# Completion signalling of the TensorE layers in the edge loop (both hidden layers, the weight layer, the near and far segment sums)

A Trainium2 kernel in raw Bass, reviewed for correctness before it was run.

## The reference

~~~python
import numpy as np
import jax
import jax.numpy as jnp
def _softmax(x, axis=-1):
    return jax.nn.softmax(x, axis=axis)
def _gelu(x):
    return jax.nn.gelu(x, approximate=True)
def _silu(x):
    return jax.nn.silu(x)
def _sigmoid(x):
    return jax.nn.sigmoid(x)
def _layernorm(x, axis=-1, eps=1e-05):
    m = jnp.mean(x, axis=axis, keepdims=True)
    v = jnp.var(x, axis=axis, keepdims=True)
    return (x - m) / jnp.sqrt(v + eps)
def _scatter_add(tgt, idx, src, axis=0):
    return tgt.at[idx].add(src)
def _segment_sum(src, seg, n):
    return jax.ops.segment_sum(src, seg, n)
kernel_name = 'mk_gnn_preln_d1_gnn_r8_450712'
def setup_inputs(seed: int=0):
    np.random.seed(seed)
    _w = jnp.asarray
    def _rec_inputs():
        import jax
        import jax.numpy as jnp
        _gk = jax.random.key(seed)
        x = -0.000202 + 1 * jax.random.normal(jax.random.fold_in(_gk, 1), (12500, 128), jnp.float32)
        src = jax.random.randint(jax.random.fold_in(_gk, 2), (200000,), 0, 12500, jnp.int32)
        dst = jnp.minimum((12500 * jax.random.uniform(jax.random.fold_in(_gk, 3), (200000,)) ** 2.0).astype(jnp.int32), 99999)
        _o = jnp.argsort(dst, stable=True)
        src = src[_o]
        dst = dst[_o]
        edge_attr_4 = -0.0005303 + 1.00001 * jax.random.normal(jax.random.fold_in(_gk, 12), (200000, 4), jnp.float32)
        edge_weight = jax.random.uniform(jax.random.fold_in(_gk, 13), (200000,), jnp.float32, 0.0, 5.99999)
        node_vec1 = jax.random.uniform(jax.random.fold_in(_gk, 14), (12500, 1), jnp.float32, 0.0, 1)
        return (x, src, dst, edge_attr_4, edge_weight, node_vec1)
    x, src, dst, edge_attr_4, edge_weight, node_vec1 = _rec_inputs()
    def _L0_gnn_setup():
        import jax, jax.numpy as jnp
        import numpy as np
        N_NODES = 6250
        N_EDGES = 62500
        MUL = 32
        NUM_RBF = 8
        CUTOFF = 6.0
        def _forward(node_input, node_attr, edge_sh_attr, edge_scalar_distances, edge_src, edge_dst, sc_ws, sc_wv, lin1_ws, lin1_wv, fc_w1, fc_w2, fc_w3, lin2_ws, lin2_wv, alpha_w):
            N = node_input.shape[0]
            dt = node_input.dtype
            d = edge_scalar_distances[:, None]
            freqs = jnp.arange(1, NUM_RBF + 1, dtype=dt) * (jnp.pi / CUTOFF)
            fd = d * freqs
            small = jnp.abs(fd) < 1e-06
            safe_fd = jnp.where(small, jnp.ones_like(fd), fd)
            rbf = jnp.where(small, jnp.ones_like(fd), jnp.sin(safe_fd) / safe_fd)
            cut = (d <= CUTOFF).astype(dt) * (0.5 * (jnp.cos(jnp.pi * d / CUTOFF) + 1.0))
            rbf = cut * rbf
            h = jax.nn.silu(rbf @ fc_w1 / jnp.sqrt(jnp.asarray(NUM_RBF, dt)))
            h = jax.nn.silu(h @ fc_w2 / jnp.sqrt(jnp.asarray(64.0, dt)))
            weight = h @ fc_w3 / jnp.sqrt(jnp.asarray(64.0, dt))
            w00, w01, w10, w11 = jnp.split(weight, 4, axis=1)
            x_s = node_input[:, :MUL]
            x_v = node_input[:, MUL:].reshape(N, MUL, 3)
            a = node_attr
            def fctp(xs, xv, ws, wv, n_in):
                inv = 1.0 / jnp.sqrt(jnp.asarray(n_in, dt))
                s = xs @ ws * a * inv
                v = jnp.einsum('nim,io->nom', xv, wv) * a[:, :, None] * inv
                return (s, v)
            sc_s, sc_v = fctp(x_s, x_v, sc_ws, sc_wv, MUL)
            l1_s, l1_v = fctp(x_s, x_v, lin1_ws, lin1_wv, MUL)
            gs = l1_s[edge_src]
            gv = l1_v[edge_src]
            sh0 = edge_sh_attr[:, 0:1]
            sh1 = edge_sh_attr[:, 1:4]
            o00 = w00 * gs * sh0
            o01 = w01[:, :, None] * gs[:, :, None] * sh1[:, None, :]
            o10 = w10[:, :, None] * gv * sh0[:, :, None]
            o11 = w11 * (jnp.einsum('ecm,em->ec', gv, sh1) / jnp.sqrt(jnp.asarray(3.0, dt)))
            msg_s = jnp.concatenate([o00, o11], axis=1)
            msg_v = jnp.concatenate([o01, o10], axis=1)
            cnt = jax.ops.segment_sum(jnp.ones((edge_dst.shape[0],), dt), edge_dst, num_segments=N)
            cnt = jnp.clip(cnt, 1.0)[:, None]
            agg_s = jax.ops.segment_sum(msg_s, edge_dst, num_segments=N) / cnt
            agg_v = jax.ops.segment_sum(msg_v, edge_dst, num_segments=N) / cnt[:, :, None]
            inv2 = 1.0 / jnp.sqrt(jnp.asarray(2 * MUL, dt))
            l2_s = agg_s @ lin2_ws * a * inv2
            l2_v = jnp.einsum('nim,io->nom', agg_v, lin2_wv) * a[:, :, None] * inv2
            alpha = jnp.tanh(agg_s @ alpha_w * a * inv2)
            out_s = sc_s + alpha * l2_s
            out_v = sc_v + alpha[:, :, None] * l2_v
            return jnp.concatenate([out_s, out_v.reshape(N, 3 * MUL)], axis=1)
        key = jax.random.key(seed)
        ks = jax.random.split(key, 16)
        f = jnp.float32
        return {'node_input': jax.random.normal(ks[0], (N_NODES, 4 * MUL), dtype=f), 'node_attr': jnp.ones((N_NODES, 1), dtype=f), 'edge_sh_attr': jax.random.normal(ks[1], (N_EDGES, 4), dtype=f), 'edge_scalar_distances': jax.random.uniform(ks[2], (N_EDGES,), dtype=f, minval=0.1, maxval=CUTOFF), 'edge_src': jax.random.randint(ks[3], (N_EDGES,), 0, N_NODES, dtype=jnp.int32), 'edge_dst': jax.random.randint(ks[4], (N_EDGES,), 0, N_NODES, dtype=jnp.int32), 'sc_ws': jax.random.normal(ks[5], (MUL, MUL), dtype=f), 'sc_wv': jax.random.normal(ks[6], (MUL, MUL), dtype=f), 'lin1_ws': jax.random.normal(ks[7], (MUL, MUL), dtype=f), 'lin1_wv': jax.random.normal(ks[8], (MUL, MUL), dtype=f), 'fc_w1': jax.random.normal(ks[9], (NUM_RBF, 64), dtype=f), 'fc_w2': jax.random.normal(ks[10], (64, 64), dtype=f), 'fc_w3': jax.random.normal(ks[11], (64, 4 * MUL), dtype=f), 'lin2_ws': jax.random.normal(ks[12], (2 * MUL, MUL), dtype=f), 'lin2_wv': jax.random.normal(ks[13], (2 * MUL, MUL), dtype=f), 'alpha_w': jax.random.normal(ks[14], (2 * MUL, 1), dtype=f) * 0.1}
    _L0_gnn_all = _L0_gnn_setup()
    _L0_gnn_in = {k: v for k, v in _L0_gnn_all.items() if k in ('sc_ws', 'sc_wv', 'lin1_ws', 'lin1_wv', 'fc_w1', 'fc_w2', 'fc_w3', 'lin2_ws', 'lin2_wv', 'alpha_w')}
    del _L0_gnn_all
    return {'x': x, 'src': src, 'dst': dst, 'edge_attr_4': edge_attr_4, 'edge_weight': edge_weight, 'node_vec1': node_vec1, 'L0_gnn_sc_ws': _L0_gnn_in['sc_ws'], 'L0_gnn_sc_wv': _L0_gnn_in['sc_wv'], 'L0_gnn_lin1_ws': _L0_gnn_in['lin1_ws'], 'L0_gnn_lin1_wv': _L0_gnn_in['lin1_wv'], 'L0_gnn_fc_w1': _L0_gnn_in['fc_w1'], 'L0_gnn_fc_w2': _L0_gnn_in['fc_w2'], 'L0_gnn_fc_w3': _L0_gnn_in['fc_w3'], 'L0_gnn_lin2_ws': _L0_gnn_in['lin2_ws'], 'L0_gnn_lin2_wv': _L0_gnn_in['lin2_wv'], 'L0_gnn_alpha_w': _L0_gnn_in['alpha_w']}
def reference(x, src, dst, edge_attr_4, edge_weight, node_vec1, L0_gnn_sc_ws, L0_gnn_sc_wv, L0_gnn_lin1_ws, L0_gnn_lin1_wv, L0_gnn_fc_w1, L0_gnn_fc_w2, L0_gnn_fc_w3, L0_gnn_lin2_ws, L0_gnn_lin2_wv, L0_gnn_alpha_w):
    import jax
    import jax.numpy as jnp
    def _L0_gnn_ref(node_input, node_attr, edge_sh_attr, edge_scalar_distances, edge_src, edge_dst, sc_ws, sc_wv, lin1_ws, lin1_wv, fc_w1, fc_w2, fc_w3, lin2_ws, lin2_wv, alpha_w):
        import jax, jax.numpy as jnp
        import numpy as np
        N_NODES = 6250
        N_EDGES = 62500
        MUL = 32
        NUM_RBF = 8
        CUTOFF = 6.0
        def _forward(node_input, node_attr, edge_sh_attr, edge_scalar_distances, edge_src, edge_dst, sc_ws, sc_wv, lin1_ws, lin1_wv, fc_w1, fc_w2, fc_w3, lin2_ws, lin2_wv, alpha_w):
            N = node_input.shape[0]
            dt = node_input.dtype
            d = edge_scalar_distances[:, None]
            freqs = jnp.arange(1, NUM_RBF + 1, dtype=dt) * (jnp.pi / CUTOFF)
            fd = d * freqs
            small = jnp.abs(fd) < 1e-06
            safe_fd = jnp.where(small, jnp.ones_like(fd), fd)
            rbf = jnp.where(small, jnp.ones_like(fd), jnp.sin(safe_fd) / safe_fd)
            cut = (d <= CUTOFF).astype(dt) * (0.5 * (jnp.cos(jnp.pi * d / CUTOFF) + 1.0))
            rbf = cut * rbf
            h = jax.nn.silu(rbf @ fc_w1 / jnp.sqrt(jnp.asarray(NUM_RBF, dt)))
            h = jax.nn.silu(h @ fc_w2 / jnp.sqrt(jnp.asarray(64.0, dt)))
            weight = h @ fc_w3 / jnp.sqrt(jnp.asarray(64.0, dt))
            w00, w01, w10, w11 = jnp.split(weight, 4, axis=1)
            x_s = node_input[:, :MUL]
            x_v = node_input[:, MUL:].reshape(N, MUL, 3)
            a = node_attr
            def fctp(xs, xv, ws, wv, n_in):
                inv = 1.0 / jnp.sqrt(jnp.asarray(n_in, dt))
                s = xs @ ws * a * inv
                v = jnp.einsum('nim,io->nom', xv, wv) * a[:, :, None] * inv
                return (s, v)
            sc_s, sc_v = fctp(x_s, x_v, sc_ws, sc_wv, MUL)
            l1_s, l1_v = fctp(x_s, x_v, lin1_ws, lin1_wv, MUL)
            gs = l1_s[edge_src]
            gv = l1_v[edge_src]
            sh0 = edge_sh_attr[:, 0:1]
            sh1 = edge_sh_attr[:, 1:4]
            o00 = w00 * gs * sh0
            o01 = w01[:, :, None] * gs[:, :, None] * sh1[:, None, :]
            o10 = w10[:, :, None] * gv * sh0[:, :, None]
            o11 = w11 * (jnp.einsum('ecm,em->ec', gv, sh1) / jnp.sqrt(jnp.asarray(3.0, dt)))
            msg_s = jnp.concatenate([o00, o11], axis=1)
            msg_v = jnp.concatenate([o01, o10], axis=1)
            cnt = jax.ops.segment_sum(jnp.ones((edge_dst.shape[0],), dt), edge_dst, num_segments=N)
            cnt = jnp.clip(cnt, 1.0)[:, None]
            agg_s = jax.ops.segment_sum(msg_s, edge_dst, num_segments=N) / cnt
            agg_v = jax.ops.segment_sum(msg_v, edge_dst, num_segments=N) / cnt[:, :, None]
            inv2 = 1.0 / jnp.sqrt(jnp.asarray(2 * MUL, dt))
            l2_s = agg_s @ lin2_ws * a * inv2
            l2_v = jnp.einsum('nim,io->nom', agg_v, lin2_wv) * a[:, :, None] * inv2
            alpha = jnp.tanh(agg_s @ alpha_w * a * inv2)
            out_s = sc_s + alpha * l2_s
            out_v = sc_v + alpha[:, :, None] * l2_v
            return jnp.concatenate([out_s, out_v.reshape(N, 3 * MUL)], axis=1)
        return _forward(node_input, node_attr, edge_sh_attr, edge_scalar_distances, edge_src, edge_dst, sc_ws, sc_wv, lin1_ws, lin1_wv, fc_w1, fc_w2, fc_w3, lin2_ws, lin2_wv, alpha_w)
    h = jnp.maximum(_layernorm(x, axis=-1), 0.0)
    x = x + _L0_gnn_ref(h, node_vec1, edge_attr_4, edge_weight, src, dst, L0_gnn_sc_ws, L0_gnn_sc_wv, L0_gnn_lin1_ws, L0_gnn_lin1_wv, L0_gnn_fc_w1, L0_gnn_fc_w2, L0_gnn_fc_w3, L0_gnn_lin2_ws, L0_gnn_lin2_wv, L0_gnn_alpha_w)
    return x
_drawn_inputs = setup_inputs
def setup_inputs(seed=0):
    import zlib
    import numpy as np
    out = dict(_drawn_inputs(seed))
    spreads = {}
    factors = {}
    for name, (base, spread) in spreads.items():
        noise = np.random.default_rng([zlib.crc32(name.encode()), seed]).standard_normal(out[name].shape)
        drawn = base * np.exp(spread * noise) if base else spread * noise
        out[name] = jnp.asarray(drawn.astype(out[name].dtype))
    for name, factor in factors.items():
        out[name] = (out[name] * factor).astype(out[name].dtype)
    return out
~~~

## The kernel before

This version passed the check below.

Parts that the change does not touch are left out, as marked.

~~~python
from contextlib import ExitStack
from dataclasses import dataclass
import numpy as np
import concourse.bass as bass
from concourse import mybir
F32 = mybir.dt.float32
I32 = mybir.dt.int32
ALU = mybir.AluOpType
ACT = mybir.ActivationFunctionType
AX_X = mybir.AxisListType.X
P = 128
NODES, DIM = 12500, 128
EDGES = 200000
MUL, RBF, HID = 32, 8, 64
CUTOFF = 6.0
EPS = 1e-5
TILES = 6
GROUP = TILES * P
SLOTS = 4
QUAD = SLOTS * GROUP
ITERS = EDGES // QUAD
assert EDGES - ITERS * QUAD <= GROUP
SEGS = 16
SEG = QUAD // SEGS
UNIT = 2 * SEG
UNITS = QUAD // (2 * UNIT)
EDGES_PAD = (ITERS + 2) * QUAD
GROUPS = (ITERS + 1) * SLOTS
OFFSET = [u * GROUP for u in range(SLOTS)]
PAIRS = TILES // 2
META = 5 * TILES
HALVES = 2
NEAR = P // HALVES
HALF_GROUP = GROUP // HALVES
assert HALF_GROUP == UNIT == PAIRS * P
NO_NODE = 1 << 20
RING = 3
NBLK = -(-NODES // P)
NB = 4
STEPS = NBLK // NB
REST = NBLK - STEPS * NB
REST_ROWS = [min(P, NODES - (STEPS * NB + j) * P) for j in range(REST)]
MSG = 8 * MUL
assert REST == 2 and NB == 4
assert STEPS % RING == 0 and (ITERS - 2 - STEPS) % RING == 0 and NB == 2 * REST
COUNT, COLS = MSG, MSG + 1
ALPHA, L2 = 0, 1 + DIM
EARLY = 22
EARLY0 = 42
PLAIN = EARLY0 - 3 - STEPS
TAIL = NBLK - EARLY * NB
PAIR = 2
assert EARLY0 % RING == 0 and PLAIN % RING == 0 and (EARLY - 1) % RING == 0
assert EARLY0 + EARLY == ITERS - 1 and TAIL == 2 * NB + REST
LAST_ROWS = 112
assert PAIRS * LAST_ROWS >= EDGES - ITERS * QUAD and EDGES - ITERS * QUAD <= HALF_GROUP
WINDOW_STEPS = (9, 14, 19)
WIDEST_STEP = 20
SPAN = 4 * CUTOFF
TINY = 2e-5 / SPAN
FAR = 65536.0 / SPAN
ROUND = 1.5 * 2 ** 23
TURN = float(np.nextafter(np.float32(2 * np.pi), np.float32(0)))
# ... lines 64 to 79 left out
def gnn_kernel(nc, x, src, dst, sh, dist, node_vec, sc_ws, sc_wv, lin1_ws, lin1_wv,
               fc_w1, fc_w2, fc_w3, lin2_ws, lin2_wv, alpha_w, out):
    lin_table = nc.dram_tensor("lin_table", [NODES, DIM], F32, kind="Internal").ap()
    near_table = nc.dram_tensor("near_table", [GROUPS * P], F32, kind="Internal").ap()
    skip_table = nc.dram_tensor("skip_table", [NODES, DIM], F32, kind="Internal").ap()
    key_table = nc.dram_tensor("key_table", [GROUPS * GROUP], F32, kind="Internal").ap()
# ... lines 86 to 92 left out
    GB = len(group_blocks())
# ... lines 94 to 105 left out
    with ExitStack() as top:
        def sb(name, shape, dt=F32, ctx=top):
            return ctx.enter_context(nc.sbuf_tensor(name, shape, dt))
        agg = sb("agg", [P, (NBLK + 1) * COLS])
        ident = sb("ident", [P, P])
        iota1 = sb("iota1", [P, P])
        w1 = sb("w1", [P, SEGS // 2, P])
        w2 = sb("w2", [P, P])
        w3 = sb("w3", [P, 2, P])
        w_sc = sb("w_sc", [P, DIM])
        w_lin2 = sb("w_lin2", [P, 2, L2])
# ... lines 117 to 135 left out
        OB = 3
        lin_out = sb("lin_out", [P, OB, NB, DIM])
        lin_stored = [top.enter_context(nc.semaphore(f"lin_stored{b}")) for b in range(OB)]
        with ExitStack() as st:
            def s1(name, shape, dt=F32):
                return sb(name, shape, dt, st)
            def sem(name):
                return st.enter_context(nc.semaphore(name))
            XB, HB = 6, 3
# ... lines 145 to 182 left out
            psT = st.enter_context(nc.psum_tensor("psT", [P, 2, NB * P], F32))
            psN = st.enter_context(nc.psum_tensor("psN", [P, 2, NB, DIM], F32))
            psW = st.enter_context(nc.psum_tensor("psW", [P, 512], F32))
            psA = st.enter_context(nc.psum_tensor("psA", [P, 512], F32))
# ... lines 187 to 204 left out
            AGG = (NBLK + 1) * COLS
            PIECES = STEPS - 3
            WEIGHT_STEPS = STEPS - 5
# ... lines 208 to 212 left out
            with nc.Block() as block:
                @block.sync
                def _(sp):
# ... lines 216 to 227 left out
                    def weights():
                        for n in range(SEGS):
                            half, q = n // 2 % 2, n // 4 * 2 + n % 2
                            yield w1[n * RBF:(n + 1) * RBF, q, half * HID:(half + 1) * HID], fc_w1
                        for half in range(2):
                            rows = slice(half * HID, (half + 1) * HID)
                            yield w2[rows, rows], fc_w2
                            yield w3[rows, half, :], fc_w3
                        yield w_sc_m[0:MUL, 0:MUL], sc_ws
                        yield w_lin2_m[0:HID, 0, 1:1 + MUL], lin2_ws
# ... lines 238 to 300 left out
                def _(act):
                    def sqrt(m):
                        act.wait_ge(mean_ready, min(2 * m + 2, STEPS + 1))
                        cols = pair_cols(m)
                        act.activation(std[:, cols], mean_all[:, cols, 1], ACT.Sqrt, bias=eps[:, 0:1]).then_inc(std_ready, 1)
                    def copy_hT(n):
                        if n <= STEPS:
# ... lines 308 to 381 left out
                def _(dve):
# ... lines 383 to 466 left out
                    def near_turns():
                        dve.wait_ge(turns_spread, 1)
                        dve.tensor_scalar(near_end[:], psA[:, 2 * P:2 * P + 1], float(NEAR), None, ALU.mult).then_inc(place_step, 1)
                        dve.tensor_scalar(near_at[:], psA[:, 2 * P:2 * P + 1], -1.0, float(NEAR), ALU.add, ALU.mult).then_inc(place_step, 1)
                    for w in (w_lin1, w_sc_m, w1, w2, w_lin2_m, w3):
                        dve.memset(w[:], 0.0).then_inc(weights_zeroed, 1)
                    stats(0)
# ... lines 474 to 515 left out
                    dve.wait_ge(const_step, 6)
                    dve.tensor_scalar(w1[:], w1[:], per_harmonic[:, 0:1], float(-CUTOFF / (SPAN * np.pi)), ALU.mult, ALU.mult).then_inc(const_step, 1)
                    dve.tensor_scalar(w3[:], w3[:], float(HID ** -0.5), None, ALU.mult).then_inc(const_step, 1)
        passes = nc.values_load(passes_i[0:1, 0:1], min_val=1, max_val=-(-NODES // NEAR) * NBLK + 1)
        with ExitStack() as st:
            def s2(name, shape, dt=F32):
                return sb(name, shape, dt, st)
            sems = []
            def sem(name):
                sems.append(st.enter_context(nc.semaphore(name)))
# ... lines 526 to 532 left out
            lin_g = s2("lin_g", [P, SLOTS * TILES, DIM])
            dist_in = s2("dist_in", [P, RING, SEG])
            far = s2("far", [P, SEG])
            wrap = s2("wrap", [P, 1])
            back = s2("back", [P, 1])
            near_lo = s2("near_lo", [P, GB, HALVES])
            near_node_i = s2("near_node_i", [P, GB, NEAR * HALVES], I32)
            near_key = s2("near_key", [P, GB, NEAR * HALVES])
            near_sums = s2("near_sums", [P, 2, MSG + 1])
            far_hot = s2("far_hot", [P, SLOTS, P])
            near_node = far_hot[:, 0:GB, :]
            assert NEAR * HALVES == P and GB <= SLOTS
            x_in = s2("x_in", [P, NB, DIM])
            rows_in = s2("rows_in", [P, NB, DIM])
            hT_in = s2("hT_in", [P, NB * P])
            sumT = s2("sumT", [P, PAIR * MSG])
            frac = s2("frac", [P, 2, SEG])
            rbf = s2("rbf", [P, SEG])
            h1 = s2("h1", [P, 2, UNIT])
            h2 = s2("h2", [P, 2, UNIT])
            onehot = s2("onehot", [P, SLOTS, TILES, NEAR])
            lin_sh = s2("lin_sh", [P, TILES, 3, MUL])
            dot = s2("dot", [P, 2, TILES, MUL])
            lin_sh0 = s2("lin_sh0", [P, 2, TILES, DIM])
            w_s = s2("w_s", [P, TILES, MUL])
            msg = s2("msg", [P, 2, TILES, MSG + 1])
            early_l2 = s2("early_l2", [P, NB // PAIR, PAIR, L2])
            early_pre = s2("early_pre", [P, NB])
# ... lines 561 to 566 left out
            ps_skip = st.enter_context(nc.psum_tensor("ps_skip", [P, NB * P], F32))
            ps_early = ps_skip[:, 0:PAIR * L2].rearrange("p (b c) -> p b c", c=L2)
            ps_h1 = st.enter_context(nc.psum_tensor("ps_h1", [P, 512], F32))
            ps_h2 = st.enter_context(nc.psum_tensor("ps_h2", [P, 512], F32))
            ps_w = st.enter_context(nc.psum_tensor("ps_w", [P, 8 * P], F32))
            ps_near = st.enter_context(nc.psum_tensor("ps_near", [P, 512], F32))
            ps_sums = st.enter_context(nc.psum_tensor("ps_sums", [P, 512], F32))
            ps_meta = st.enter_context(nc.psum_tensor("ps_meta", [P, 512], F32))
            ps_k, ps_quot = ps_meta[:, SLOTS * META:SLOTS * META + SEG], ps_meta[:, 512 - SEG:]
            assert SLOTS * META + 2 * SEG <= 512
            def last_group(i):
                return isinstance(i, int) and i == ITERS
            def sums_bank(i):
                return ps_h1 if last_group(i) else ps_sums
            def ps_nodes(i):
                return sums_bank(i)[:, 0:COLS]
            key_step = sem("key_step")
# ... lines 584 to 599 left out
            k_ready, frac_ready, sine_ready, rbf_ready = sem("k_ready"), sem("frac_ready"), sem("sine_ready"), sem("rbf_ready")
            h1_done, h1_ready, h2_done, h2_ready = sem("h1_done"), sem("h1_ready"), sem("h2_done"), sem("h2_ready")
            w_ready, w_copied, w_read = sem("w_ready"), sem("w_copied"), sem("w_read")
            msg_ready, sums_ready = sem("msg_ready"), sem("sums_ready")
            onehot_ready, lin_sh_ready, dot_ready = sem("onehot_ready"), sem("lin_sh_ready"), sem("dot_ready")
            lin_sh0_ready, w_s_ready, o00_ready, o10_ready = (
                sem("lin_sh0_ready"), sem("w_s_ready"), sem("o00_ready"), sem("o10_ready"))
            lo_added, agg_ready, meta_ready = sem("lo_added"), sem("agg_ready"), sem("meta_ready")
            near_ready, near_copied = sem("near_ready"), sem("near_copied")
            recip_done, quot_ready = sem("recip_done"), sem("quot_ready")
            state_step, near_step, near_out, far_ready, harm_ready = sem("state_step"), sem("near_step"), sem("near_out"), sem("far_ready"), sem("harm_ready")
# ... lines 611 to 641 left out
            REST_X = 16 * REST
            SKIP_STORES = 16 * (REST + STEPS)
# ... lines 644 to 649 left out
            KEY_STEPS = HALVES
            NEAR_FIRST, NEAR_PER = GB + 3, 2
            NEAR_STEPS = [NEAR_FIRST + NEAR_PER * (b + 1) for b in range(GB)]
# ... lines 653 to 656 left out
            def message(u):
                m = msg[:, u % 2]
                vec = m[:, :, 2 * MUL:MSG].rearrange("p t (m o c) -> p t m o c", m=3, o=2)
                return m[:, :, 0:MUL], m[:, :, MUL:2 * MUL], vec[:, :, :, 0, :], vec[:, :, :, 1, :]
            def spread_m(ap):
                return ap.unsqueeze(2).to_broadcast([P, TILES, 3, MUL])
            assert [s.num for s in sems] == list(range(sems[0].num, sems[0].num + len(sems)))
            with nc.Fori(0, passes):
                nc.sync.sem_clear(range(sems[0].num, sems[0].num + len(sems)))
                nc.all_engine_barrier()
                with nc.Block() as block:
                    @block.sync
                    def _(sp):
# ... lines 670 to 679 left out
                        def load_dist(s):
                            part = dist[edges(s.i)].rearrange("(s c) -> s c", c=SEG)
                            sp.dma_start(dist_in[:, s.phase], part.unsqueeze(1).to_broadcast([SEGS, RBF, SEG])).then_inc(dist_landed[s.phase], 16)
                        def load_rest():
                            for b, rows in skip_rows(0):
# ... lines 685 to 727 left out
                        load_dist(turn_of(2))
                        def body(s, share=False, early=False, store=False):
                            if share and not isinstance(s.i, int):
                                sp.wait_ge(rows_stored, REST_X + 16 * (s.i - 1))
# ... lines 732 to 768 left out
                            sp.wait_ge(near_in[c], loads(last))
                            sp.wait_ge(dist_landed[c], loads(turn_of(ITERS + 1 - (ITERS + 1 - c) % RING)))
                        sp.wait_ge(x_landed, REST_X + 16 * STEPS)
                        for c in range(RING):
                            sp.wait_ge(early_in[c], 16 * len(range(c, EARLY, RING)))
                        sp.wait_ge(rows_stored, SKIP_STORES + 16 * EARLY)
                    @block.gpsimd
                    def _(pool):
                        def gather(s, u, first=False):
                            if not first:
                                if u == 0:
                                    pool.wait_ge(src_in[s.phase], src_loads(s))
                                pool.wait_ge(near_ready, s.i * SLOTS + u - SLOTS + 1)
                                pool.nop(nofuse=True)
                            rows = slice(0, LAST_ROWS if isinstance(s.i, int) and s.i == ITERS else P)
                            tiles = range(TILES)[held(s.i)]
                            for k, t in enumerate(tiles):
                                if not first and k == 2:
                                    pool.wait_ge(h2_done, s.i * SLOTS + u)
                                    pool.nop(nofuse=True)
                                if not first and k == 4:
                                    pool.wait_ge(sums_ready, s.i * SLOTS + u - SLOTS + 1)
                                    pool.nop(nofuse=True)
                                col = t % HALVES * PAIRS + t // HALVES
                                pool.indirect_dma_start(
                                    slot_tiles(s, u)[rows, t, :], None, lin_table,
                                    bass.IndirectOffsetOnAxis(ap=src_ix[rows, s.phase, u, col:col + 1], axis=0)).then_inc(gathered[u], 16)
                        for b in range(OB):
                            pool.wait_ge(lin_stored[b], 16 * (len(range(b, STEPS, OB)) + (REST if b == STEPS % OB else 0)))
                        for u in range(SLOTS):
                            gather(turn_of(0), u, first=True)
                        with pool.Fori(0, (ITERS - 2) // RING) as t:
                            for k in range(RING):
                                for u in range(SLOTS):
                                    gather(turn_in(t, 1, k), u)
                        for u in range(SLOTS):
                            gather(turn_of(ITERS - 1), u)
                        gather(turn_of(ITERS), 0)
                        for u in range(SLOTS):
                            pool.wait_ge(gathered[u], landed(turn_of(ITERS if u == 0 else ITERS - 1), u))
                        pool.dma_reset()
                    @block.tensor
                    def _(pe):
                        def layer1(i, k):
                            i, k = i + k // UNITS, k % UNITS
                            if k == 0:
                                pe.wait_ge(rbf_ready, i + 1)
                            at_least(pe, h1_ready, i * UNITS + k)
                            rows = slice(k * 4 * RBF, (k + 1) * 4 * RBF)
                            for part in range(2):
                                mm = pe.matmul(ps_h1[:, part * SEG:(part + 1) * SEG], w1[rows, 2 * k + part, :], rbf[rows, :],
                                               start=True, stop=True)
                            mm.then_inc(h1_done, 1)
                        def layer2(i, k, first=False):
                            i, k = i + k // UNITS, k % UNITS
                            if first:
                                pe.wait_ge(h1_ready, k + 1)
                            at_least(pe, h2_ready, i * UNITS + k)
                            pe.matmul(ps_h2[:, 0:UNIT], w2[:], h1[:, k % 2, :], start=True, stop=True).then_inc(h2_done, 1)
                        def layer3(i, u):
                            i, u = i + u // SLOTS, u % SLOTS
                            if isinstance(i, int) and (i == ITERS or (i == 0 and u == 0)):
                                pe.wait_ge(h2_ready, i * UNITS + u + 1)
                            at_least(pe, w_copied, i * SLOTS + u)
                            cols = h2[:, u % 2, :].rearrange("p (c j) -> p j c", j=PAIRS)
                            for j in range(PAIRS):
                                mm = pe.matmul(ps_w[:, 2 * j * P:(2 * j + 2) * P], cols[:, j, :], w3[:], start=True, stop=True)
                            mm.then_inc(w_ready, 1)
                        def near_layer(i, u):
                            n = i * SLOTS + u
                            pe.wait_ge(msg_ready, n + 1)
                            if isinstance(i, int) and i == ITERS:
                                pe.wait_ge(near_copied, n)
                            for j in range(PAIRS):
                                for half in range(1 if isinstance(i, int) and i == ITERS else HALVES):
                                    t = j * HALVES + half
                                    mm = pe.matmul(ps_near[half * NEAR:(half + 1) * NEAR, 0:MSG + 1], onehot[:, u, t, :], msg[:, u % 2, t, :],
                                                   start=(j == 0), stop=(j == PAIRS - 1))
                            mm.then_inc(near_ready, 1)
                        def segment_sum(i, u):
                            n = i * SLOTS + u
                            pe.wait_ge(near_copied, n + 1)
                            if not last_group(i):
                                pe.wait_ge(agg_ready, n + 1)
                            pe.matmul(ps_nodes(i), far_hot[:, u, :], near_sums[:, u % 2, :], start=True, stop=True).then_inc(sums_ready, 1)
                        def turn_early(n, k):
                            if isinstance(n, int) and n == 0 and k == 0:
                                pe.wait_ge(skip_ready, STEPS + 1)
                            else:
                                pe.wait_ge(early_kept, early_pairs(n, k))
                            for b in range(PAIR):
                                for c in range(2):
                                    mm = pe.transpose(ps_skip[:, (2 * b + c) * P:(2 * b + c + 1) * P], early_block(n, PAIR * k + b)[:, c * P:(c + 1) * P], ident[:])
                            mm.then_inc(early_turned, 1)
                        def apply_early(n, k):
                            pe.wait_ge(early_copied, early_pairs(n, k) + 1)
                            for b in range(PAIR):
                                for c in range(2):
                                    mm = pe.matmul(ps_early[:, b, :], sumT[:, (2 * b + c) * P:(2 * b + c + 1) * P], w_lin2[:, c, :], start=(c == 0), stop=(c == 1))
                            mm.then_inc(early_done, 1)
                        def turn_rows(i):
                            pe.wait_ge(centered, i + 1)
                            at_least(pe, skip_ready, i)
                            for b, rows in skip_rows(i):
                                mm = pe.transpose(ps_skip[:, b * P:b * P + rows], rows_in[0:rows, b, :], ident[0:rows, 0:rows])
                            mm.then_inc(rows_turned, 1)
                        def skip_layer(i):
                            pe.wait_ge(hT_ready, i + 1)
                            for b, rows in skip_rows(i):
                                mm = pe.matmul(ps_skip[0:rows, b * P:(b + 1) * P], hT_in[:, b * P:b * P + rows], w_sc[:], start=True, stop=True)
                            mm.then_inc(sc_done, 1)
                        layer1(0, 0)
                        layer1(0, 1)
                        layer2(0, 0, first=True)
                        layer1(0, 2)
                        layer2(0, 1, first=True)
                        layer3(0, 0)
                        def body(i, share=False, early=False, finish=False, last=False):
                            for u in range(SLOTS):
                                if share and u == 1:
                                    turn_rows(i)
                                if not last or u + 3 <= SLOTS:
                                    layer1(i, u + 3)
                                if not last or u + 2 <= SLOTS:
                                    layer2(i, u + 2)
                                layer3(i, u + 1)
                                if u > 0:
                                    segment_sum(i, u - 1)
                                elif not isinstance(i, int) or i > 0:
                                    segment_sum(i - 1, SLOTS - 1)
                                near_layer(i, u)
                                if share and u == 1:
                                    skip_layer(i)
                                if finish and u == 0:
                                    apply_early(i - 1 - EARLY0, 1)
# ... lines 904 to 921 left out
                    def _(act):
# ... lines 923 to 931 left out
                        def silu1(i, k):
                            i, k = i + k // UNITS, k % UNITS
                            act.wait_ge(h1_done, i * UNITS + k + 1)
                            act.activation(h1[:, k % 2, :], ps_h1[:, 0:UNIT], ACT.Silu,
                                           scale=float(RBF ** -0.5)).then_inc(h1_ready, 1)
                        def silu2(i, k):
                            i, k = i + k // UNITS, k % UNITS
                            act.wait_ge(h2_done, i * UNITS + k + 1)
                            act.activation(h2[:, k % 2, :], ps_h2[:, 0:UNIT], ACT.Silu,
                                           scale=float(HID ** -0.5)).then_inc(h2_ready, 1)
                        def scale_lin(s, u):
# ... lines 943 to 952 left out
                        def copy_w(i, u):
                            i, u = i + u // SLOTS, u % SLOTS
                            n = i * SLOTS + u
                            act.wait_ge(w_ready, n + 1)
                            at_least(act, w_read, n - 1)
                            act.activation(w_sb[:, u % 2, :], ps_w[:, 0:TILES * P], ACT.Copy).then_inc(w_copied, 1)
                        def copy_near(i, u):
                            n = i * SLOTS + u
                            act.wait_ge(near_ready, n + 1)
                            act.activation(near_sums[:, u % 2, :], ps_near[:, 0:MSG + 1], ACT.Copy).then_inc(near_copied, 1)
                        def center(i):
                            act.wait_ge(x_landed, REST_X + 16 * i)
# ... lines 965 to 985 left out
                        def early_tanh(n, k):
                            cols = slice(PAIR * k, PAIR * (k + 1))
                            act.wait_ge(early_pre_ready, early_pairs(n, k) + 1)
                            act.activation(early_alpha[:, cols], early_pre[:, cols], ACT.Tanh).then_inc(early_alpha_ready, 1)
                        distances(turn_of(0))
                        sines(0)
# ... lines 992 to 1000 left out
                        for u in range(2):
                            scale_lin(turn_of(0), u)
                        def body(s, share=False, early=False, finish=False, last=False):
                            i = s.i
                            n = i - EARLY0
# ... lines 1006 to 1053 left out
                    def _(dve):
                        def advance():
                            dve.tensor_scalar(near_at[:], near_at[:], float(NEAR), None, ALU.add).then_inc(state_step, 1)
                            dve.wait_ge(state_step, 1)
                            dve.tensor_tensor(wrap[:], near_at[:], near_end[:], ALU.is_ge).then_inc(state_step, 1)
# ... lines 1059 to 1070 left out
                            for b in range(GB):
                                dve.tensor_tensor(near_node[:, b, :].rearrange("p (h r) -> p h r", h=HALVES),
                                                  iota1[:, 0:NEAR].unsqueeze(1).to_broadcast([P, HALVES, NEAR]),
                                                  near_lo[:, b, :].unsqueeze(2).to_broadcast([P, HALVES, NEAR]), ALU.add).then_inc(near_step, 1)
                            dve.wait_ge(near_step, GB)
                            dve.tensor_copy(near_node_i[:], near_node).then_inc(near_step, 1)
# ... lines 1077 to 1080 left out
                        def keys(b):
                            n = group_blocks()[b][1]
                            part = near_key[0:n, b, :]
                            dve.wait_ge(near_step, NEAR_FIRST + NEAR_PER * b)
                            dve.scalar_tensor_tensor(out=part, in0=near_node[0:n, b, :], scalar=win_hi[0:n, b:b + 1], in1=part,
                                                     op0=ALU.is_lt, op1=ALU.mult).then_inc(near_step, 1)
                            dve.wait_ge(near_step, NEAR_FIRST + NEAR_PER * b + 1)
                            dve.scalar_tensor_tensor(out=part, in0=near_node[0:n, b, :], scalar=win_lo[0:n, b:b + 1], in1=part,
                                                     op0=ALU.is_ge, op1=ALU.mult).then_inc(near_step, 1)
                            if b >= 2:
                                dve.wait_ge(key_out[b - 2], 16)
                            for half in range(HALVES):
                                cols = slice(half * HALF_GROUP, (half + 1) * HALF_GROUP)
                                keys_of = key_all[0:n, b % 2, :].rearrange("g (e h) -> g h e", h=HALVES)[:, half, :]
                                dve.tensor_scalar(keys_of, dst_f[0:n, b, cols], near_lo[0:n, b, half:half + 1], None,
                                                  ALU.subtract).then_inc(key_step, 1)
                        def quotient(s):
# ... lines 1098 to 1103 left out
                            dve.scalar_tensor_tensor(out=ps_quot, in0=dist_in[:, s.phase], scalar=CUTOFF, in1=ps_quot,
                                                     op0=ALU.is_le, op1=ALU.mult).then_inc(quot_ready, 1)
                        dve.memset(msg[:, :, :, MSG:], 1.0).then_inc(agg_ready, 1)
                        advance()
                        keys(0)
# ... lines 1109 to 1123 left out
                        def basis(i):
                            dve.wait_ge(square_ready, i + 1)
                            dve.wait_ge(quot_ready, i + 1)
                            dve.scalar_tensor_tensor(out=ps_quot, in0=frac[:, 1, :], scalar=-1.0, in1=ps_quot,
                                                     op0=ALU.add, op1=ALU.mult).then_inc(cut_ready, 1)
                            at_least(dve, h1_done, i * UNITS)
                            dve.wait_ge(cut_ready, i + 1)
                            dve.tensor_tensor(rbf[:], frac[:, 0, :], ps_quot, ALU.mult).then_inc(rbf_ready, 1)
                        def products(s, u):
                            s, u = s.ahead(u // SLOTS), u % SLOTS
# ... lines 1134 to 1145 left out
                        def columns(s, u):
# ... lines 1147 to 1149 left out
                            h = held(i)
                            far = dve.tensor_scalar(far_hot[:, u, :], iota1[:], near_at_node[:, s.phase, u:u + 1], None, ALU.is_equal)
                            if isinstance(i, int) and i == ITERS:
                                far.then_inc(far_set, 1)
                                dve.wait_ge(far_set, 1)
                                far = dve.memset(far_hot[NEAR:, u, :], 0.0)
                            far.then_inc(far_ready, 1)
                            dve.wait_ge(meta_ready, n + 1)
                            dve.tensor_tensor(onehot[:, u, h], iota1[:, 0:NEAR].unsqueeze(1).to_broadcast([P, TILES, NEAR])[:, h],
                                              ps_key(u).unsqueeze(2).to_broadcast([P, TILES, NEAR])[:, h], ALU.is_equal)
                            dve.wait_ge(lin_sh_ready, n + 1)
                            dve.tensor_reduce(dot[:, u % 2, h], lin_sh[:, h].rearrange("p t m c -> p t c m"), AX_X, ALU.add).then_inc(dot_ready, 1)
                        def late(s, u):
# ... lines 1163 to 1171 left out
                            dve.wait_ge(lin_sh0_ready, n + 1)
                            at_least(dve, near_ready, n - 1)
                            dve.tensor_tensor(o10[:, h], scaled[:, h, MUL:].rearrange("p t (m c) -> p t m c", m=3), spread_m(w_part(u, 2))[:, h],
                                              ALU.mult)
# ... lines 1176 to 1189 left out
                        def early_alphas(n, k):
                            cols = slice(PAIR * k, PAIR * (k + 1))
                            dve.wait_ge(early_kept, early_pairs(n, k) + 1)
                            if k == 0:
                                dve.wait_ge(early_step, n * 3 + 3)
                            dve.tensor_tensor(early_pre[:, cols], early_l2[:, k, :, ALPHA], early_scale[:, cols], ALU.mult).then_inc(early_pre_ready, 1)
                        def finish_early(s, k):
                            n = s.i - EARLY0
                            cols = slice(PAIR * k, PAIR * (k + 1))
                            dve.wait_ge(early_alpha_ready, early_pairs(n, k) + 1)
                            dve.tensor_tensor(early_gain[:, cols], early_alpha[:, cols], early_scale[:, cols], ALU.mult).then_inc(early_gain_ready, 1)
                            if k == 0:
                                dve.wait_ge(early_in[s.phase], 16 * (s.full - EARLY0 // RING + 1))
# ... lines 1203 to 1215 left out
                        def accumulate(i, u):
                            n = i * SLOTS + u
                            g = i * SLOTS + OFFSET[u] // GROUP
                            blk = dve.value_load(blk_i[0:1, bass.ds(g, 1)], min_val=0, max_val=NBLK - 1)
                            dve.wait_ge(sums_ready, n + 1)
                            dve.wait_ge(agg_ready, n + 1)
                            for k, (part, added) in enumerate(((at_lo, lo_added), (at_hi, agg_ready))):
                                rows = agg[:, bass.ds(blk * COLS + k * COLS, COLS)]
                                dve.scalar_tensor_tensor(out=rows, in0=ps_nodes(i), scalar=part[:, bass.ds(g, 1)],
                                                         in1=rows, op0=ALU.mult, op1=ALU.add).then_inc(added, 1)
                        fractions(0)
# ... lines 1227 to 1237 left out
                        columns(turn_of(0), 1)
                        def body(s, share=False, early=False, finish=False, last=False):
                            i = s.i
                            n = i - EARLY0
# ... lines 1242 to 1277 left out
        with ExitStack() as st:
            def s3(name, shape, dt=F32):
                return sb(name, shape, dt, st)
            def sem(name):
                return st.enter_context(nc.semaphore(name))
# ... lines 1283 to 1290 left out
            result = s3("result", [P, TAIL, DIM])
            turned = s3("turned", [P, PAIRS_3, PAIR * MSG])
            ps_pair = st.enter_context(nc.psum_tensor("ps_pair", [P, PAIRS_3, 512], F32))
            at_least_one, inv_ready, scale_ready, pre_ready = sem("at_least_one"), sem("inv_ready"), sem("scale_ready"), sem("pre_ready")
# ... lines 1295 to 1302 left out
            with nc.Block() as block:
# ... lines 1304 to 1316 left out
                def _(pe):
                    for k in range(PAIRS_3):
                        for b in range(PAIR):
                            for c in range(2):
                                mm = pe.transpose(ps_pair[:, k, (2 * b + c) * P:(2 * b + c + 1) * P], whole[:, PAIR * k + b, c * P:(c + 1) * P], ident[:])
                        mm.then_inc(pair_turned, 1)
                    for k in range(PAIRS_3):
                        pe.wait_ge(copied_by_dve if k % 2 else copied_by_act, k // 2 + 1)
                        for b in range(PAIR):
                            for c in range(2):
                                mm = pe.matmul(l2_of(k)[:, b, :], turned[:, k, (2 * b + c) * P:(2 * b + c + 1) * P], w_lin2[:, c, :], start=(c == 0), stop=(c == 1))
                        mm.then_inc(pair_done, 1)
                @block.vector
                def _(dve):
# ... lines 1331 to 1363 left out
                def _(act):
# ... lines 1365 to 1367 left out
                    for k in range(PAIRS_3):
                        cols = slice(PAIR * k, PAIR * (k + 1))
                        act.wait_ge(pre_ready, k + 1)
                        act.activation(alpha[:, cols], pre[:, cols], ACT.Tanh).then_inc(alpha_ready, 1)
                    act.wait_ge(block_ready, PAIRS_3)
                    act.dma_start(rest_rows(out, 0), result[0:REST_ROWS[0], 2 * NB, :]).then_inc(out_stored, 16)
def kernel(x, src, dst, edge_attr_4, edge_weight, node_vec1, L0_gnn_sc_ws, L0_gnn_sc_wv, L0_gnn_lin1_ws, L0_gnn_lin1_wv,
# ... lines 1375 to 1386 left out
    }
    nc = bacc.Bacc("TRN2", target_bir_lowering=False, num_devices=1)
    arrays, args = {}, []
    for name, a in inputs.items():
        arrays[f"in_{name}"] = np.ascontiguousarray(a)
        args.append(nc.dram_tensor(f"in_{name}", arrays[f"in_{name}"].shape, mybir.dt.from_np(arrays[f"in_{name}"].dtype),
                                   kind="ExternalInput").ap())
    args.append(nc.dram_tensor("out_dram", (NODES, DIM), F32, kind="ExternalOutput").ap())
# ... lines 1395 to 1397 left out
~~~

## The change

In the edge loop, five TensorE stages that feed other engines no longer hang their semaphore increment on the last matmul of the stage. Each now issues its matmuls and then a separate, non-fusable drain that carries the increment of `h1_done`, `h2_done`, `w_ready`, `near_ready` or `sums_ready`. The drain lets the increment fire only once everything issued before it on TensorE has finished. Counts, waits, buffers and arithmetic stay as they were.

~~~diff
--- before.py
+++ after.py
@@ -815,43 +815,45 @@
                                 pe.wait_ge(rbf_ready, i + 1)
                             at_least(pe, h1_ready, i * UNITS + k)
                             rows = slice(k * 4 * RBF, (k + 1) * 4 * RBF)
                             for part in range(2):
-                                mm = pe.matmul(ps_h1[:, part * SEG:(part + 1) * SEG], w1[rows, 2 * k + part, :], rbf[rows, :],
+                                pe.matmul(ps_h1[:, part * SEG:(part + 1) * SEG], w1[rows, 2 * k + part, :], rbf[rows, :],
                                                start=True, stop=True)
-                            mm.then_inc(h1_done, 1)
+                            pe.drain(fusable=False).then_inc(h1_done, 1)
                         def layer2(i, k, first=False):
                             i, k = i + k // UNITS, k % UNITS
                             if first:
                                 pe.wait_ge(h1_ready, k + 1)
                             at_least(pe, h2_ready, i * UNITS + k)
-                            pe.matmul(ps_h2[:, 0:UNIT], w2[:], h1[:, k % 2, :], start=True, stop=True).then_inc(h2_done, 1)
+                            pe.matmul(ps_h2[:, 0:UNIT], w2[:], h1[:, k % 2, :], start=True, stop=True)
+                            pe.drain(fusable=False).then_inc(h2_done, 1)
                         def layer3(i, u):
                             i, u = i + u // SLOTS, u % SLOTS
                             if isinstance(i, int) and (i == ITERS or (i == 0 and u == 0)):
                                 pe.wait_ge(h2_ready, i * UNITS + u + 1)
                             at_least(pe, w_copied, i * SLOTS + u)
                             cols = h2[:, u % 2, :].rearrange("p (c j) -> p j c", j=PAIRS)
                             for j in range(PAIRS):
-                                mm = pe.matmul(ps_w[:, 2 * j * P:(2 * j + 2) * P], cols[:, j, :], w3[:], start=True, stop=True)
-                            mm.then_inc(w_ready, 1)
+                                pe.matmul(ps_w[:, 2 * j * P:(2 * j + 2) * P], cols[:, j, :], w3[:], start=True, stop=True)
+                            pe.drain(fusable=False).then_inc(w_ready, 1)
                         def near_layer(i, u):
                             n = i * SLOTS + u
                             pe.wait_ge(msg_ready, n + 1)
                             if isinstance(i, int) and i == ITERS:
                                 pe.wait_ge(near_copied, n)
                             for j in range(PAIRS):
                                 for half in range(1 if isinstance(i, int) and i == ITERS else HALVES):
                                     t = j * HALVES + half
-                                    mm = pe.matmul(ps_near[half * NEAR:(half + 1) * NEAR, 0:MSG + 1], onehot[:, u, t, :], msg[:, u % 2, t, :],
+                                    pe.matmul(ps_near[half * NEAR:(half + 1) * NEAR, 0:MSG + 1], onehot[:, u, t, :], msg[:, u % 2, t, :],
                                                    start=(j == 0), stop=(j == PAIRS - 1))
-                            mm.then_inc(near_ready, 1)
+                            pe.drain(fusable=False).then_inc(near_ready, 1)
                         def segment_sum(i, u):
                             n = i * SLOTS + u
                             pe.wait_ge(near_copied, n + 1)
                             if not last_group(i):
                                 pe.wait_ge(agg_ready, n + 1)
-                            pe.matmul(ps_nodes(i), far_hot[:, u, :], near_sums[:, u % 2, :], start=True, stop=True).then_inc(sums_ready, 1)
+                            pe.matmul(ps_nodes(i), far_hot[:, u, :], near_sums[:, u % 2, :], start=True, stop=True)
+                            pe.drain(fusable=False).then_inc(sums_ready, 1)
                         def turn_early(n, k):
                             if isinstance(n, int) and n == 0 and k == 0:
                                 pe.wait_ge(skip_ready, STEPS + 1)
                             else:
~~~

## The check

The check is the build for the chip, then a run in the instruction-level simulator with its race detector on. The run must end, and the outputs must be finite and agree with the reference within bounds. The ways it can end:

A. it passes
B. a data race: two accesses to the same memory (SBUF, PSUM or DRAM) that nothing orders, a PSUM bank conflict among them
C. a semaphore race: a wait that different increments can meet, or an increment or clear that is not ordered with a wait and can change what the wait sees
D. deadlock or hang: instructions wait on each other for ever, whether the build finds the cycle, the simulator stops, or the run times out
E. NaN or inf turns up in an output or on the way
F. wrong values: finite, but they differ from the reference by more than the check allows
G. a read of memory that was never written or still holds another tile's data, or an access out of bounds
H. the build refuses the kernel: no space, an operand or instruction that the hardware rules do not allow, or a check of the builder such as low-precision accumulation
I. the chip stops the program with an error

## The review, before the run

**Does the new increment still mean that the data is in PSUM?** This is the main risk. An increment on a trailing nop would fire once the matmul was dispatched, and every consumer would then race it. The carrier here is `pe.drain(fusable=False).then_inc(...)`. The Trainium skill's PSUM page rules out the nop and names a drain as the place for a standalone increment, because it waits until the engine is fully idle. `fusable=False` appears intended to stop the builder folding the drain into a neighbour. If the race detector follows that rule, each consumer stays ordered behind all matmuls of its stage:
- `silu1` reads `ps_h1` after `h1_done`.
- `silu2` reads `ps_h2` after `h2_done`.
- `copy_w` reads `ps_w` after `w_ready`.
- `copy_near` reads `ps_near` after `near_ready`.
- `accumulate` reads `ps_nodes(i)` after `sums_ready`.

**Counts.** QUAD is 3072, SEG 192, UNIT 384, UNITS 4, ITERS 65.
- Each helper call still increments exactly once. The drain stands outside the `part`, `j` and `half` loops, where `mm.then_inc` stood.
- `layer1` makes three calls in the prologue and four per turn. In the last turn only `u + 3 <= SLOTS` runs, giving 65·4+1 = 261 increments. The highest wait is `i * UNITS + k + 1` = 261.
- `layer2` also reaches 261 (two prologue calls). `layer3` does too (one prologue call).
- The call sites of `near_layer` and `segment_sum` are untouched, so `near_ready` and `sums_ready` keep their counts.
- In every helper shown, TensorE alone increments these five semaphores, in program order. No wait can be met by a different increment.

**Deadlock.** A drain waits only for earlier TensorE instructions, and none of those needs a later one. In the prologue, `layer1(0, 1)` waits for `h1_ready` 1. ScalarE gives that after `h1_done` 1, whose drain comes earlier in the stream. The same holds for `layer2(0, 1)` and `h2_ready`. TensorE loses overlap between layers, but no cycle is added.

**Reuse of inputs.** Consumers also use these semaphores to overwrite matmul operands.
- `basis` rewrites `rbf` after `at_least(dve, h1_done, i * UNITS)`.
- `late` rewrites `msg` after `at_least(dve, near_ready, n - 1)`.
- `gather` refills `lin_g` after a wait on `near_ready`.
- A drain covers operand reads as well as PSUM writes, and its increment comes no earlier in program order than the old one.

**Reuse of PSUM.** The guards in front of the matmuls are unchanged.
- `at_least(pe, h1_ready, ...)` guards `ps_h1`, `h2_ready` guards `ps_h2`, and `w_copied` guards `ps_w`.
- `ps_near` is protected because `segment_sum` for the previous group waits on `near_copied` before the next `near_layer`.
- `ps_sums` is protected by `agg_ready`. The last group uses `ps_h1` instead.
- `layer1` uses a different 32-row slice for each `k` in one bank. The drain separates those matmuls even more firmly than before.

**Clears between passes.** `sem_clear` at the top of the `passes` loop precedes `nc.all_engine_barrier()` and follows the end of the previous block. The drains lie inside the block, as the matmuls did, so the order of clear and increment is as before.

**Python scope.** In the five helpers every use of `mm` is gone with its assignment. `turn_early`, `apply_early`, `turn_rows` and `skip_layer` keep their own `mm`. No name is left dangling.

**Shapes and numerics.** Operands, the `start`/`stop` flags and the summation order are identical. `ps_h1` takes 2·192 columns. `ps_w` is written at 0:256, 256:512 and 512:768, none of which crosses a bank. The near sums take 257 columns. No new read of unwritten memory appears.

**Least trusted place.** It is the pair of lines formed by `pe.matmul(...)` and the drain after it. Everything depends on the builder accepting `fusable=False` with an increment and on the detector crediting a drain with completion of earlier matmuls. The Tile notes describe loop and tail barriers as drain plus semaphores, so a detector that ignored drains could hardly order blocks. That leaves only a small doubt.

Chances: A 0.78, B 0.09, C 0.02, D 0.03, E 0.01, F 0.01, G 0.01, H 0.04, I 0.01.

Forecast: A.

## The result

The version passed the check. It also gave the right result on a Trainium2 chip.

## Which parts matter

Each of these was run through the same check:

- the change without its part at lines 827 to 827 (from `pe.matmul(ps_h2[:, 0:UNIT], w2[:], h1[:, k % 2, :], start=True, stop=T`) of the kernel before: passed the check
- the change without its part at lines 835 to 836 (from `mm = pe.matmul(ps_w[:, 2 * j * P:(2 * j + 2) * P], cols[:, j, :], w3[:`) of the kernel before: passed the check
- the change without its part at lines 853 to 853 (from `pe.matmul(ps_nodes(i), far_hot[:, u, :], near_sums[:, u % 2, :], start`) of the kernel before: passed the check

## Why

**The increment on the drain.** Each of the five stages now ends in a line such as `pe.drain(fusable=False).then_inc(h1_done, 1)`. The Trainium skill's PSUM page rejects a trailing nop as a completion signal and accepts a drain, because a drain waits until the engine is idle. So `silu1`, `silu2`, `copy_w`, `copy_near` and `accumulate` still read PSUM only after the matmuls of their stage have written it. A nop in the drain's place would be the unsafe sequence that page describes (not run here).

**Counts.** The drain stands outside the `part`, `j` and `half` loops, exactly where `mm.then_inc` stood.
- QUAD is 3072, so ITERS is 65 and UNITS is 4.
- `layer1` is called three times in the prologue, four times in each of turns 0 to 63 and twice in the last turn, which makes 261. `silu1` waits for `i * UNITS + k + 1`, and at i = 65, k = 0 that is also 261.
- This takes the calls outside the shown `body` lines to be unchanged, and the diff touches none of them.
- With the drain one level deeper in `layer3`, `w_ready` would rise by three per call. `copy_w` could then read columns of `ps_w` not yet written (not run). Without the increment, ScalarE would wait for ever (not run).

**Operands used again.** Several two-slot buffers rest on program order on TensorE, and the change keeps that order.
- `silu1` writes `h1[:, k % 2, :]` after `h1_done` k + 1. The other reader of that slot, `layer2` for k − 2, stands before `layer1` for k in the stream: the prologue puts `layer2(0, 0, first=True)` before `layer1(0, 2)`, and `body` keeps the distance.
- `silu2` and `h2` are related in the same way through `layer3` for k − 2.
- `copy_near` writes `near_sums[:, u % 2, :]` after `near_ready`, and `body` issues `segment_sum(i, u - 1)` before `near_layer(i, u)`. The older reader of the slot is earlier still.
- A drain placed after all of these covers their reads. A reordering of the calls, or a carrier that does not wait for completion, could break them (neither was run).

**No cycle.** A drain waits only for earlier TensorE work. `layer1(0, 1)` needs `h1_ready` 1, which ScalarE gives after the drain of `layer1(0, 0)`, earlier in the stream. No matmul in front of a drain needs an increment that only that drain or a later one gives.

**What the runs decide.** The full change passed and was right on a chip. With the old form put back in `layer2`, in `layer3` or in `segment_sum`, it passed as well, and the kernel before, with the old form in all five places, passed too. So both carriers, the last matmul and the drain, satisfy the check, and the three mixes that were run passed. Passing the check did not depend on the drain.

**What is not settled.** `layer1` and `near_layer` were not put back one at a time. No run shows a nop in the drain's place. Nothing shown measures the lost overlap between layers, or why `fusable=False` was given and whether it matters.

## On a chip

A simulator pass alone leaves open whether an increment carried by a separate instruction really comes after the matmuls have landed on hardware. Here a Trainium2 run gave the right result, and the Trainium skill's PSUM page supports it: a drain waits for the engine to go fully idle. A right result on the chip does not show the timing margin, and no timing is shown.

## The review in hindsight

The forecast was right. The deciding step was to separate a drain from a nop as the carrier ("rules out the nop and names a drain as the place for a standalone increment") and then to check that each call still increments once, up to 261.

There are two small flaws. The section on reuse of inputs left out the double-buffered `h1`, `h2` and `near_sums`, which are also exposed to a change of signal: in the lines shown, their slots are protected by the order of the TensorE calls in the prologue and `body` together with the changed semaphores. It also listed `lin_g` among overwritten matmul operands, though none of the five changed stages reads it; the `near_ready` wait in `gather` reaches it only indirectly.

The remark that a detector ignoring drains "could hardly order blocks" was inference, not a line of code. The review kept a 0.09 chance on a race for that doubt, which was reasonable before the run.

## What to carry to other kernels

When an increment moves from the producing instruction to a separate one, first ask what that carrier waits for: a drain on the producing engine waits for that engine to go idle, while a nop waits for dispatch alone. Then check that it sits at the same loop level, so that the counts stand. List every reader of the semaphore, including those that overwrite operands and rely on program order of the producing engine. Runs that pass with either form show that the new signal is not needed to pass that check, so any reason to keep it has to come from elsewhere.
